# A change to a kernel

A Trainium2 kernel in raw Bass. Each change is traced through the code before it is run; then its result is given, and at the end why.

## The inputs

From the reference program:

~~~python
kernel_name = 'mk_rec_standalone_d1_rec_r8_857b22'
~~~

The reference program's inputs, by name, type and shape:

~~~text
r_x: int32 [1024, 100]
L0_rec_W1: float32 [256, 5000]
L0_rec_b1: float32 [256]
L0_rec_W2: float32 [625, 256]
L0_rec_b2: float32 [625]
~~~

## The kernel

This version passes the check below.

~~~python
import concourse.bass as bass
import concourse.mybir as mybir
from contextlib import ExitStack
BATCH, IDS, N_IDS, D, CLASSES = 1024, 100, 5000, 256, 625
P = 128
LO = 128
LO_BITS = 7
HI = -(-N_IDS // LO)
TILE = 128
TILES = BATCH // TILE
BANK = 512
D_HALVES = D // P
CUT = min(CLASSES, BANK)
HOT_ROWS = 32
HOT_SLOTS = 4
HOT_STEPS = TILE // HOT_ROWS
COUNT_ROWS = 16
COUNT_SLOTS = 2
COUNT_STEPS = TILE // COUNT_ROWS
ROWS_PER_BANK = COUNT_ROWS // 2
CHUNKS = 10
CHUNK_HI = HI // CHUNKS
PE_CHUNKS = [0, 1, 2]
DVE_CHUNKS = [c for c in range(CHUNKS) if c not in PE_CHUNKS]
SPLITS = [[3, 4, 5], [6, 7], [8, 9], []]
FIRST_TILE = [[0, 1], [3, 4], [5, 6], [7, 8], [9, 2]]
HI_BEFORE = [11, 20, 28, 34]
assert HOT_STEPS == HOT_SLOTS and 2 * len(HI_BEFORE) == COUNT_STEPS
assert CHUNK_HI * CHUNKS == HI and CHUNK_HI * D == 2 * BANK and ROWS_PER_BANK * HI <= BANK
def recommender(nc, ids, w1, b1, w2, b2, out):
    f32, f32r, bf16, i32 = mybir.dt.float32, mybir.dt.float32r, mybir.dt.bfloat16, mybir.dt.int32
    ALU, ACT = mybir.AluOpType, mybir.ActivationFunctionType
    with ExitStack() as ctx:
        def sb(name, shape, dt):
            return ctx.enter_context(nc.sbuf_tensor(name, shape, dt))
        def sem(name):
            return ctx.enter_context(nc.semaphore(name))
        ids_i = sb("ids_i", [IDS, BATCH], i32)
        lows_i = sb("lows_i", [IDS, BATCH], i32)
        wrap = lows_i[:, :].bitcast(f32)
        lows = sb("lows", [IDS, BATCH, 2], bf16)
        highs = sb("highs", [IDS, BATCH, 2], bf16)
        digit = sb("digit", [P, LO], bf16)
        hot = sb("hot", [IDS, HOT_SLOTS, HOT_ROWS, LO + HI], bf16)
        bits = sb("bits", [P, 2, HI, TILE], f32r)
        with nc.sbuf_tensor("w1_place", [P, HI, 2, D], f32) as w1_place:
            w1_s = w1_place[:, :, 1, :]
        w_parts = sb("w_parts", [P, HI, 2, D], f32r)
        w2_s = sb("w2_s", [P, D_HALVES, CLASSES], f32)
        b1_s = sb("b1_s", [P, D_HALVES], f32)
        b2_s = sb("b2_s", [P, CLASSES], f32)
        ident = sb("ident", [P, P], f32)
        neg_ident = sb("neg_ident", [P, P], f32r)
        h_high = sb("h_high", [TILE, D], f32)
        h = sb("h", [TILE, D], f32)
        hT = sb("hT", [P, D_HALVES, TILE], f32)
        y = sb("y", [TILE, 2, CLASSES], f32)
        counts = ctx.enter_context(nc.psum_tensor("counts", [P, COUNT_SLOTS, 2, BANK], f32))
        acc = ctx.enter_context(nc.psum_tensor("acc", [TILE, 2 * BANK], f32))
        fin = ctx.enter_context(nc.psum_tensor("fin", [P, 2 * BANK], f32))
        def diff(c):
            return acc if c == PE_CHUNKS[0] else fin
        hT_psum = [acc[:, half * BANK:half * BANK + D].rearrange("p (c b) -> p c b", c=D_HALVES)
                   for half in range(2)]
        ids_landed = [sem(f"ids_landed{n}") for n in range(3)]
        small_landed = sem("small_landed")
        w_landed = [sem(f"w_landed{c}") for c in range(CHUNKS)]
        const_made = sem("const_made")
        vec_chain = sem("vec_chain")
        digits_int = sem("digits_int")
        digits_ready = sem("digits_ready")
        w_high_ready = sem("w_high_ready")
        neg_ident_ready = sem("neg_ident_ready")
        w_diff = sem("w_diff")
        w_low_pe = sem("w_low_pe")
        w_low_dve = sem("w_low_dve")
        w1_used = sem("w1_used")
        hot_ready = sem("hot_ready")
        counted = sem("counted")
        bits_ready = sem("bits_ready")
        acc_ready = sem("acc_ready")
        h_high_ready = sem("h_high_ready")
        h_ready = sem("h_ready")
        hT_in_psum = sem("hT_in_psum")
        hT_ready = sem("hT_ready")
        fin_ready = sem("fin_ready")
        y_ready = sem("y_ready")
        y_stored = [sem(f"y_stored{half}") for half in range(2)]
        pieces = [(0, TILE), (TILE, 2 * TILE), (2 * TILE, BATCH)]
        def turns(eng, first, last, turn, **how):
            with eng.Fori(0, (last - first + 1) // 2) as pair:
                turn(pair * 2 + first, 1, **how)
                turn(pair * 2 + first + 1, 0, **how)
        block = ctx.enter_context(nc.Block())
        @block.sync
        def _(sp):
            for c in range(CHUNKS):
                if c < len(pieces):
                    lo, hi = pieces[c]
                    sp.dma_start(ids_i[:, lo:hi], ids[:, lo:hi]).then_inc(ids_landed[c], 16)
                ks = slice(c * CHUNK_HI, (c + 1) * CHUNK_HI)
                sp.dma_start(w1_s[:, ks, :], w1[:, ks, :]).then_inc(w_landed[c], 16)
            with sp.Fori(0, TILES // 2) as pair:
                for half in range(2):
                    t = pair * 2 + half
                    sp.wait_ge(y_ready, t + 1)
                    sp.dma_start(out[bass.ds(t * TILE, TILE), :], y[:, half, :]).then_inc(y_stored[half], 16)
            for half in range(2):
                sp.wait_ge(y_stored[half], 16 * (TILES // 2))
        @block.gpsimd
        def _(pool):
            nc.gpsimd.iota(digit[:, :], pattern=[[1, LO]], base=0, channel_multiplier=0,
                           allow_small_or_imprecise_dtypes=True).then_inc(const_made, 1)
            nc.gpsimd.memset(ident[:, :], 0.0).then_inc(const_made, 1)
            pool.wait_ge(const_made, 2)
            nc.gpsimd.affine_select(out=ident[:, :], in_=ident[:, :], compare_op=ALU.not_equal, fill=1.0,
                                    base=0, pattern=[[-1, P]], channel_multiplier=1).then_inc(const_made, 1)
        @block.vector
        def _(dve):
            def cut(t, part):
                rows = bass.ds(t * TILE, TILE)
                x, low = ids_i[:, rows], lows_i[:, rows]
                if part == 0:
                    nc.vector.tensor_scalar(wrap[:, rows], x, 0.0, float(N_IDS + 1), ALU.is_lt, ALU.mult)\
                        .then_inc(vec_chain, 1)
                elif part == 1:
                    dve.wait_ge(vec_chain, 3 * t + 1)
                    nc.vector.tensor_tensor(x, x, wrap[:, rows], ALU.add).then_inc(vec_chain, 1)
                elif part == 2:
                    dve.wait_ge(vec_chain, 3 * t + 2)
                    nc.vector.tensor_scalar(low, x, LO - 1, None, ALU.bitwise_and).then_inc(vec_chain, 1)
                else:
                    dve.wait_ge(vec_chain, 3 * t + 3)
                    nc.vector.tensor_scalar(x, x, LO_BITS, None, ALU.arith_shift_right).then_inc(digits_int, 1)
            def one_hot(t, step):
                rows = bass.ds(t * TILE + step * HOT_ROWS, HOT_ROWS)
                for digits, at, n in ((lows, 0, LO), (highs, LO, HI)):
                    last = nc.vector.tensor_tensor(
                        hot[:, step, :, at:at + n].rearrange("m b (v w) -> m b v w", w=2),
                        digits[:, rows, :].unsqueeze(2).broadcast_to([IDS, HOT_ROWS, n // 2, 2]),
                        digit[0:IDS, 0:n].rearrange("m (v w) -> m v w", w=2).unsqueeze(1)
                        .broadcast_to([IDS, HOT_ROWS, n // 2, 2]), ALU.is_equal)
                last.then_inc(hot_ready, 1)
            def one_hot_again(t, step):
                dve.wait_ge(counted, (t - 1) * COUNT_STEPS + (step + 1) * (COUNT_STEPS // HOT_STEPS))
                if step == 0:
                    dve.wait_ge(digits_ready, t + 1)
                one_hot(t, step)
            def split_low(c):
                ks = slice(c * CHUNK_HI, (c + 1) * CHUNK_HI)
                dve.wait_ge(w_high_ready, c + 1)
                dve.wait_ge(w1_used, DVE_CHUNKS.index(c) + 1)
                nc.vector.tensor_tensor(w_parts[:, ks, 1, :], w1_s[:, ks, :],
                                        w_parts[:, ks, 0, :].bitcast(f32), ALU.subtract)\
                    .then_inc(w_low_dve, 1)
            def add_halves(t, half, first):
                dve.wait_ge(h_high_ready, t + 1)
                if not first:
                    dve.wait_ge(hT_in_psum, t)
                nc.vector.tensor_tensor(h[:, :], acc[:, half * BANK + D:half * BANK + 2 * D], h_high[:, :], ALU.add)\
                    .then_inc(h_ready, 1)
            def finish(t, half, fresh=False):
                dve.wait_ge(fin_ready, t + 1)
                if not fresh:
                    dve.wait_ge(y_stored[half], (t - half) * 8)
                nc.vector.tensor_tensor(y[:, half, :], fin[:, 0:CLASSES], b2_s[:, :], ALU.add)\
                    .then_inc(y_ready, 1)
            def turn(t, half, hots=True, cuts=True, first=False, fresh=False):
                for step in range(HOT_STEPS):
                    for c in SPLITS[step] if first else []:
                        split_low(c)
                    if hots and cuts:
                        if step < 3:
                            cut(t + 3, step)
                        if step == 2:
                            cut(t + 3, 3)
                    if hots:
                        one_hot_again(t + 2, step)
                    if step == 1:
                        add_halves(t, half, first)
                if hots:
                    finish(t, half, fresh or first)
            dve.wait_ge(ids_landed[0], 16)
            for part in range(4):
                cut(0, part)
            dve.wait_ge(const_made, 1)
            dve.wait_ge(digits_ready, 1)
            one_hot(0, 0)
            dve.wait_ge(ids_landed[1], 16)
            cut(1, 0)
            one_hot(0, 1)
            cut(1, 1)
            one_hot(0, 2)
            cut(1, 2)
            cut(1, 3)
            one_hot(0, 3)
            dve.wait_ge(ids_landed[2], 16)
            for step in range(HOT_STEPS):
                one_hot_again(1, step)
                if step < 3:
                    cut(2, step)
                if step == 2:
                    cut(2, 3)
            dve.wait_ge(small_landed, 3 * 16)
            turn(0, 0, first=True)
            turn(1, 1, fresh=True)
            turn(2, 0)
            turns(dve, 3, TILES - 4, turn)
            turn(TILES - 3, 1, cuts=False)
            add_halves(TILES - 2, 0, first=False)
            add_halves(TILES - 1, 1, first=False)
            finish(TILES - 2, 0)
            finish(TILES - 1, 1)
        @block.scalar
        def _(act):
            act.dma_start(w2_s[:, :, :], w2).then_inc(small_landed, 16)
            act.dma_start(b1_s[:, :], b1).then_inc(small_landed, 16)
            act.dma_start(b2_s[:, :], b2.broadcast_to([P, CLASSES])).then_inc(small_landed, 16)
            def widen(t):
                rows = bass.ds(t * TILE, TILE)
                act.wait_ge(digits_int, t + 1)
                for src, dst in ((lows_i, lows), (ids_i, highs)):
                    last = nc.scalar.activation(
                        dst[:, rows, :], src[:, rows].unsqueeze(2).broadcast_to([IDS, TILE, 2]), ACT.Copy)
                last.then_inc(digits_ready, 1)
            def split_high(c):
                ks = slice(c * CHUNK_HI, (c + 1) * CHUNK_HI)
                act.wait_ge(w_landed[c], 16)
                nc.scalar.activation(w_parts[:, ks, 0, :], w1_s[:, ks, :], ACT.Copy).then_inc(w_high_ready, 1)
            def take_low(c):
                act.wait_ge(w_diff, PE_CHUNKS.index(c) + 1)
                nc.scalar.activation(w_parts[:, c * CHUNK_HI:(c + 1) * CHUNK_HI, 1, :],
                                     diff(c)[:, :].rearrange("p (k d) -> p k d", d=D), ACT.Copy)\
                    .then_inc(w_low_pe, 1)
            def to_bits(t, half, step, fresh=False):
                rows = bits[:, half, :, step * COUNT_ROWS:(step + 1) * COUNT_ROWS]
                act.wait_ge(counted, t * COUNT_STEPS + step + 1)
                if step == 0 and not fresh:
                    act.wait_ge(acc_ready, t - 1)
                nc.scalar.activation(
                    rows.rearrange("p k (x b) -> p x b k", x=2),
                    counts[:, step % COUNT_SLOTS, :, 0:ROWS_PER_BANK * HI]
                    .rearrange("p x (b k) -> p x b k", k=HI), ACT.Sign).then_inc(bits_ready, 1)
            def take_high(t, half, first):
                act.wait_ge(acc_ready, t + 1)
                if not first:
                    act.wait_ge(h_ready, t)
                nc.scalar.activation(h_high[:, :], acc[:, half * BANK:half * BANK + D], ACT.Copy).then_inc(h_high_ready, 1)
            def take_hT(t, half, first=False):
                act.wait_ge(hT_in_psum, t + 1)
                if not first:
                    act.wait_ge(fin_ready, t)
                for c in range(D_HALVES):
                    last = nc.scalar.activation(hT[:, c, :], hT_psum[half][:, c, :], ACT.Identity,
                                                bias=b1_s[:, c:c + 1])
                last.then_inc(hT_ready, 1)
            def turn(t, half, bits_too=True, widen_too=True, first=False):
                take_high(t, half, first)
                for step in range(COUNT_STEPS):
                    if bits_too:
                        to_bits(t + 2, half, step)
                    if step == 1:
                        take_hT(t, half, first)
                    if bits_too and widen_too and step == 3:
                        widen(t + 3)
            act.wait_ge(const_made, 3)
            nc.scalar.activation(neg_ident[:, :], ident[:, :], ACT.Copy, scale=-1.0).then_inc(neg_ident_ready, 1)
            widen(0)
            split_high(0)
            split_high(1)
            to_bits(0, 0, 0, fresh=True)
            take_low(0)
            to_bits(0, 0, 1, fresh=True)
            split_high(2)
            to_bits(0, 0, 2, fresh=True)
            to_bits(0, 0, 3, fresh=True)
            take_low(1)
            widen(1)
            for step in range(4, COUNT_STEPS):
                to_bits(0, 0, step, fresh=True)
            take_low(2)
            for step in range(COUNT_STEPS):
                to_bits(1, 1, step, fresh=True)
                if step < 7:
                    split_high(step + 3)
                if step == 5:
                    widen(2)
            act.wait_ge(small_landed, 3 * 16)
            turn(0, 0, first=True)
            turns(act, 1, TILES - 4, turn)
            turn(TILES - 3, 1, widen_too=False)
            turn(TILES - 2, 0, bits_too=False)
            turn(TILES - 1, 1, bits_too=False)
        @block.tensor
        def _(pe):
            def count(t, step, first=False):
                if step % (HOT_ROWS // COUNT_ROWS) == 0:
                    pe.wait_ge(hot_ready, t * HOT_STEPS + step // (HOT_ROWS // COUNT_ROWS) + 1)
                if not (first and step < COUNT_SLOTS):
                    pe.wait_ge(bits_ready, t * COUNT_STEPS + step - COUNT_SLOTS + 1)
                for r in range(COUNT_ROWS):
                    row = step * COUNT_ROWS + r
                    digits = hot[:, row // HOT_ROWS, row % HOT_ROWS, :]
                    at = (r % ROWS_PER_BANK) * HI
                    last = nc.tensor.matmul(counts[:, step % COUNT_SLOTS, r // ROWS_PER_BANK, at:at + HI],
                                            digits[:, 0:LO], digits[:, LO:LO + HI], start=True, stop=True)
                last.then_inc(counted, 1)
            def first_layer_begins(t, fresh=False):
                pe.wait_ge(bits_ready, (t + 1) * COUNT_STEPS)
                if not fresh:
                    pe.wait_ge(h_ready, t - 1)
            def first_layer(t, half, lo, hi, split=True):
                for k in range(lo, hi):
                    if not split and k % CHUNK_HI == 0 and k // CHUNK_HI in DVE_CHUNKS:
                        pe.wait_ge(w_low_dve, DVE_CHUNKS.index(k // CHUNK_HI) + 1)
                    last = nc.tensor.matmul(acc[:, half * BANK:(half + 1) * BANK], bits[:, half, k, :],
                                            w_parts[:, k].rearrange("p x d -> p (x d)"),
                                            start=(k == 0), stop=(k == HI - 1))
                if hi == HI:
                    last.then_inc(acc_ready, 1)
            def first_layer_of_first_tile(c):
                for k in range(c * CHUNK_HI, (c + 1) * CHUNK_HI):
                    ends = c == FIRST_TILE[-1][-1] and (k + 1) % CHUNK_HI == 0
                    if c in PE_CHUNKS:
                        if k % CHUNK_HI == 0:
                            pe.wait_ge(w_low_pe, PE_CHUNKS.index(c) + 1)
                        last = nc.tensor.matmul(acc[:, 0:BANK], bits[:, 0, k, :],
                                                w_parts[:, k].rearrange("p x d -> p (x d)"),
                                                start=(k == 0), stop=ends)
                    else:
                        if k % CHUNK_HI == 0:
                            pe.wait_ge(w_landed[c], 16)
                        last = nc.tensor.matmul(acc[:, 0:D], bits[:, 0, k, :].bitcast(f32), w1_s[:, k, :],
                                                start=False, stop=False)
                if c in DVE_CHUNKS:
                    last.then_inc(w1_used, 1)
                elif ends:
                    last.then_inc(acc_ready, 1)
            def transpose_h(t, half):
                pe.wait_ge(h_ready, t + 1)
                for c in range(D_HALVES):
                    last = nc.tensor.transpose(hT_psum[half][:, c, :], h[:, c * P:(c + 1) * P], ident[:, :])
                last.then_inc(hT_in_psum, 1)
            def second_layer(t, first=False):
                pe.wait_ge(hT_ready, t + 1)
                if not first:
                    pe.wait_ge(y_ready, t)
                for lo, hi in ((0, CUT), (CUT, CLASSES)):
                    for c in range(D_HALVES):
                        last = nc.tensor.matmul(fin[:, lo:hi], hT[:, c, :], w2_s[:, c, lo:hi],
                                                start=(c == 0), stop=(c == D_HALVES - 1))
                last.then_inc(fin_ready, 1)
            def turn(t, half, count_too=True, first=False):
                done = 0
                first_layer_begins(t + 1, fresh=first)
                for n, before in enumerate(HI_BEFORE):
                    first_layer(t + 1, 1 - half, done, before, split=not first)
                    done = before
                    if count_too:
                        count(t + 2, 2 * n)
                        count(t + 2, 2 * n + 1)
                    if n == 0:
                        transpose_h(t, half)
                    if n == 1 and count_too:
                        second_layer(t, first)
                first_layer(t + 1, 1 - half, done, HI, split=not first)
                if not count_too:
                    second_layer(t)
            def subtract_high(c):
                pe.wait_ge(w_high_ready, c + 1)
                n = PE_CHUNKS.index(c)
                if n >= 2:
                    pe.wait_ge(w_low_pe, n)
                k0, per_bank = c * CHUNK_HI, CHUNK_HI // 2
                for bank in range(2):
                    ks = slice(k0 + bank * per_bank, k0 + (bank + 1) * per_bank)
                    to = diff(c)[:, bank * BANK:(bank + 1) * BANK]
                    nc.tensor.matmul(to, ident[:, :], w1_s[:, ks, :],
                                     start=True, stop=False)
                    last = nc.tensor.matmul(to, neg_ident[:, :], w_parts[:, ks, 0, :], start=False, stop=True)
                last.then_inc(w_diff, 1)
            pe.wait_ge(const_made, 3)
            pe.wait_ge(neg_ident_ready, 1)
            for n in range(COUNT_STEPS // 2):
                if n < len(PE_CHUNKS):
                    subtract_high(PE_CHUNKS[n])
                count(0, 2 * n, first=True)
                count(0, 2 * n + 1, first=True)
            first_layer_begins(0, fresh=True)
            for n, chunks in enumerate(FIRST_TILE):
                for c in chunks:
                    first_layer_of_first_tile(c)
                if n < COUNT_STEPS // 2:
                    count(1, 2 * n)
                    count(1, 2 * n + 1)
            pe.wait_ge(small_landed, 3 * 16)
            turn(0, 0, first=True)
            turns(pe, 1, TILES - 4, turn)
            turn(TILES - 3, 1)
            turn(TILES - 2, 0, count_too=False)
            transpose_h(TILES - 1, 1)
            second_layer(TILES - 1)
def kernel(r_x, L0_rec_W1, L0_rec_b1, L0_rec_W2, L0_rec_b2):
    import numpy as np
    import concourse.bacc as bacc
    from concourse.bass_utils import run_bass_kernel_spmd
    w1 = np.zeros((HI * LO, D), np.float32)
    w1[:N_IDS] = np.asarray(L0_rec_W1).T
    arrays = {
        "ids": np.ascontiguousarray(np.asarray(r_x).T),
        "w1": np.ascontiguousarray(w1.reshape(HI, LO, D).transpose(1, 0, 2)),
        "b1": np.ascontiguousarray(np.asarray(L0_rec_b1).reshape(D_HALVES, P).T),
        "w2": np.ascontiguousarray(np.asarray(L0_rec_W2).T.reshape(D_HALVES, P, CLASSES).transpose(1, 0, 2)),
        "b2": np.ascontiguousarray(np.asarray(L0_rec_b2).reshape(1, CLASSES)),
    }
    nc = bacc.Bacc("TRN2", target_bir_lowering=False, num_devices=1)
    drams = [nc.dram_tensor(name, a.shape, mybir.dt.from_np(a.dtype), kind="ExternalInput").ap()
             for name, a in arrays.items()]
    out = nc.dram_tensor("out", (BATCH, CLASSES), mybir.dt.float32, kind="ExternalOutput").ap()
    recommender(nc, *drams, out)
    return run_bass_kernel_spmd(nc, [arrays], core_ids=[0]).results[0]["out"]
~~~

## The check

Each version is built for the chip and then run in the instruction-level simulator with its race detector on. The run must end, and the outputs must be finite and agree with the reference within bounds. A version can fail by a data race, a semaphore race, a deadlock, NaN or inf, wrong values, a read of memory that it has not written, or a refusal by the build. The simulator fills memory that was never written with NaN and refuses most reads of bytes that still belong to an earlier tile.

## Change 1, to the kernel above

~~~diff
--- before.py
+++ after.py
@@ -59,7 +59,7 @@
         acc = ctx.enter_context(nc.psum_tensor("acc", [TILE, 2 * BANK], f32))
         fin = ctx.enter_context(nc.psum_tensor("fin", [P, 2 * BANK], f32))
         def diff(c):
-            return acc if c == PE_CHUNKS[0] else fin
+            return (acc, fin)[PE_CHUNKS.index(c) % 2]
         hT_psum = [acc[:, half * BANK:half * BANK + D].rearrange("p (c b) -> p c b", c=D_HALVES)
                    for half in range(2)]
         ids_landed = [sem(f"ids_landed{n}") for n in range(3)]
@@ -273,18 +273,18 @@
             to_bits(0, 0, 1, fresh=True)
             split_high(2)
             to_bits(0, 0, 2, fresh=True)
+            widen(1)
             to_bits(0, 0, 3, fresh=True)
             take_low(1)
-            widen(1)
             for step in range(4, COUNT_STEPS):
                 to_bits(0, 0, step, fresh=True)
             take_low(2)
             for step in range(COUNT_STEPS):
+                if step == 5:
+                    widen(2)
                 to_bits(1, 1, step, fresh=True)
                 if step < 7:
                     split_high(step + 3)
-                if step == 5:
-                    widen(2)
             act.wait_ge(small_landed, 3 * 16)
             turn(0, 0, first=True)
             turns(act, 1, TILES - 4, turn)
@@ -370,7 +370,7 @@
                 pe.wait_ge(w_high_ready, c + 1)
                 n = PE_CHUNKS.index(c)
                 if n >= 2:
-                    pe.wait_ge(w_low_pe, n)
+                    pe.wait_ge(w_low_pe, n - 1)
                 k0, per_bank = c * CHUNK_HI, CHUNK_HI // 2
                 for bank in range(2):
                     ks = slice(k0 + bank * per_bank, k0 + (bank + 1) * per_bank)
~~~

### Trace

1. The hunks, in order.
   - `diff(c)`: chunks 0, 1, 2 mapped to acc, fin, fin; they now map to acc, fin, acc. It touches both banks of each PSUM tensor, written by `subtract_high` and read by `take_low`.
   - ACT prologue: `widen(1)` moves from after `take_low(1)` to before `to_bits(0, 0, 3)`. It touches digits_int, digits_ready, lows, highs.
   - ACT tile-1 loop: `widen(2)` moves from the end of step 5 to its beginning, ahead of `to_bits(1, 1, 5)`.
   - `subtract_high`: for n = 2 the wait goes from w_low_pe >= 2 to w_low_pe >= 1.

2. Is the new wait right for the previous user of the same PSUM? Chunk 2 (n = 2) now writes acc. Its previous reader is `take_low(0)`, whose increment makes w_low_pe 1. `pe.wait_ge(w_low_pe, n - 1)` waits for 1, so the write follows that read. Chunk 1 writes fin, which nothing used before. On the entry side the pair of edits agrees.

3. Does chunk 2's source exist? `pe.wait_ge(w_high_ready, c + 1)` waits for 3, given by `split_high(2)`, which ACT issues before `to_bits(0, 0, 2)`. PE has by then issued counts 0 to 3. `count(0, 2)` needs bits_ready 1 and `count(0, 3)` needs 2, both from earlier ACT work. No cycle here.

4. Can the earlier `widen(1)` hang? It waits for digits_int >= 2, from DVE's `cut(1, 3)`. Ahead of that, DVE waits only for ids_landed[0], const_made 1, digits_ready 1 (from `widen(0)`), ids_landed[1] and vec_chain. None depends on `to_bits(0, 0, 3)`. Its rows 128 to 255 of lows and highs are disjoint from the rows 0 to 127 that `one_hot(0, ...)` reads. Closed by `dve.wait_ge(digits_ready, 1)` being the only ACT dependency.

5. Can the earlier `widen(2)` hang? It needs digits_int 3, from `cut(2, 3)` at DVE step 2, after `one_hot_again(1, 2)`, which waits for counted >= 6. Tile 0's counts give 8, all before tile 1's bits. digits_ready 2, needed at DVE step 0, comes from `widen(1)`, earlier on ACT. It closes.

6. Now the exit side of acc: who writes acc after chunk 2's difference, and does that writer wait for `take_low(2)`? ACT order is `to_bits(0, 0, 4..7)`, then `take_low(2)`, then `to_bits(1, 1, 0)`. `take_low(2)` waits for w_diff >= 3 and reads `diff(2)[:, :]`, now all 1024 columns of acc, both banks. Its completion makes w_low_pe 3.

7. PE after `count(0, 7)` runs `first_layer_begins(0, fresh=True)`: bits_ready >= 8, with no h_ready wait. The eighth increment comes from `to_bits(0, 0, 7)`, which stands before `take_low(2)` on ACT. Next comes `FIRST_TILE[0] = [0, 1]`. For c = 0 the wait is `pe.wait_ge(w_low_pe, PE_CHUNKS.index(c) + 1)`, that is 1, met long ago by `take_low(0)`. The matmul with k = 0 then writes `acc[:, 0:BANK]` with start=True.

8. Is there any other edge from `take_low(2)` to that matmul? For c = 1 the wait is w_low_pe >= 2, met by `take_low(1)`, ahead of `to_bits(0, 0, 4)`. Value 3 is awaited only for c = 2, in the last group `[9, 2]`, after the matmuls of all other chunks. `count(1, 0)` comes after chunks 0 and 1 and waits for bits_ready 7. Nothing orders the read of acc bank 0 before chunk 0's writes. The former mapping put this read on fin, whose next writer is `second_layer(0)`, much later.

9. Do they meet in time? The completion of `to_bits(0, 0, 7)` releases PE, and ACT goes straight on to `take_low(2)`, with w_diff already 3 because PE issued `subtract_high(2)` before counts 4 to 7. The copy reads 1024 elements per partition at about one element per cycle, bank 0 first, while PE writes bank 0 on all 128 partitions. The Trainium skill's PSUM page says a TensorE write and a ScalarE read on one bank and quadrant collide, with wrong read data. Chunk 2's low parts would also be corrupted, but that follows from the race.

10. The remaining acc users are closed: chunk 2's own first-layer matmuls wait for w_low_pe 3, and tile 1's writes to bank 1 come later on PE. fin is free after `take_low(1)`.

11. Weighing: the `widen` moves and the entry wait hold. The fault is the unordered pair `take_low(2)` reading acc bank 0 against chunk 0's first-layer matmuls writing it, present on every schedule. Wrong values are only its consequence. The forecast is a data race with a PSUM bank conflict.

Verdict before the run: it fails with a data race (chance of passing: 3 in 100).

### Result

The version failed with a data race.

~~~text
PsumBankConflict: PSUM bank conflict (core 0): PE WRITE(acc) and the earlier Activation READ(acc) both use PSUM bank 4, partitions 0-31, and nothing orders them: the earlier instruction is Activation instruction #22 and engine PE is only synchronized with Activation instructions through #21.
Prior Instruction I-380 : ACT Activation wait:S[w_diff]>=3 out=[dt.float32r@w_parts_set+4352:[[20480, 128], [512, 4], [1, 256]]] in=[dt.float32@acc_set:[[1024, 128], [1, 1024]], 0, 1, 0] func=ActivationFunctionType.Copy  update:S[w_low_pe]++1
Current Instruction I-781 :  PE Matmult wait:S[w_low_pe]>=1 out=[dt.float32@acc_set:[[1024, 128], [1, 512]]] in=[dt.float32r@w_parts_set:[[20480, 128], [1, 512]], dt.float32r@bits_set:[[10240, 128], [1, 128]]] start_tensor_calc=True stop_tensor_calc=False tile_size=(128, 128) tile_position=(0, 0) 
~~~

## Trying a fix

Steps 6 to 8 found this. I-380 is `take_low(2)`, Activation #22; I-781 is chunk 0's k = 0 matmul, whose `w_low_pe` >= 1 covers Activation only through #21. Before writing acc, that wait must reach 3, the count that `take_low(2)` gives.

~~~diff
--- before.py
+++ after.py
@@ -324,5 +324,5 @@
                     if c in PE_CHUNKS:
                         if k % CHUNK_HI == 0:
-                            pe.wait_ge(w_low_pe, PE_CHUNKS.index(c) + 1)
+                            pe.wait_ge(w_low_pe, len(PE_CHUNKS))
                         last = nc.tensor.matmul(acc[:, 0:BANK], bits[:, 0, k, :],
                                                 w_parts[:, k].rearrange("p x d -> p (x d)"),
~~~

Chunk 0 now waits for `w_low_pe` 3, so every `take_low` read of acc and fin precedes the first-layer writes. The added risk is a deadlock: `take_low(2)` needs only `w_diff` 3 and the earlier Activation work, and PE issues `subtract_high(2)` and all eight counts of tile 0 before this wait. Chunks 1 and 2 find it already met. The alternating `diff`, its entry wait and both `widen` moves stay; a fault hidden behind the first is the smaller remaining risk. Chance of passing: 94 in 100.

The patched version passed the check.

The run confirms that a wait for `w_low_pe` 3 before chunk 0's first write closes the reported conflict with no deadlock; the patched version was not run on a chip. The patch cures the fault and keeps all of change 1. It gives up the overlap that the old mapping allowed between `take_low(2)` and chunks 0 and 1 on PE. The `widen` moves passed with the rest; neither was tested alone. The try credited `w_low_pe` >= 1 with too much: #21 is `to_bits(0, 0, 7)`, which PE covers by the wait for `bits_ready` 8 in `first_layer_begins(0, fresh=True)`, while `w_low_pe` 1 is the count that `take_low(0)` gives.

## Why change 1 failed

The deciding rule, from the Trainium skill's PSUM page, is that two engines need ordering per bank and quadrant. In the passing kernel chunk 2 used `fin`, so `take_low(0)` was the only difference read of `acc`, and chunk 0's wait for 1 covered it. A chip would be harmed if the accesses overlap, which this order makes likely: `PSUM_COLLISION` and wrong low parts for chunk 2.

The trace in hindsight. Steps 7 and 8 decided it, and they hold: the waits that PE meets before chunk 0's write stop short of `take_low(2)`, and value 3 was awaited only for chunk 2. The result confirms that pair by name. Step 10 is wrong that the remaining users of `acc` are closed: the matmuls of chunks 1, 3 and 4 also write bank 0 of `acc` with no wait that covers `take_low(2)`, for the first such wait is that of `count(1, 2)` for `bits_ready` 9. The patch orders them as well, since they follow chunk 0 on PE. The patched version keeps the alternating `diff`, both `widen` moves and the entry wait `n - 1` and passes, which agrees with steps 2, 4 and 5 as far as the simulator goes. The overlap in time argued in step 9 remains an estimate; no chip run shows it.

To carry over. When a scratch result is moved to another PSUM tensor, check the next writer of its banks and quadrants as well as their previous reader: where that writer is on another engine than the moved read, some wait ahead of it must cover the moved read, through its own increment or one ordered after it, and an increment issued just before that read does not cover it.
